# A change to a kernel

A Trainium2 kernel in Tile for eight cores. Each change is traced through the code before it is run; then its result is given, and at the end why.

## The inputs

From the reference program:

~~~python
kernel_name = 'mk_xattn_ffn_d1_seqx_r4_418a57'
~~~

The reference program's inputs, by name, type and shape, before any split over the cores:

~~~text
x: bfloat16 [16, 256, 512]
ctx_2048: bfloat16 [16, 256, 512]
L0_ffn_w_gate: bfloat16 [2048, 512]
L0_ffn_w_up: bfloat16 [2048, 512]
L0_ffn_w_down: bfloat16 [512, 2048]
~~~

## The kernel

This version passes the check below.

~~~python
from contextlib import ExitStack
from concourse import bass, mybir
from concourse.libnrt import (
    PhysicalAddress,
    get_dma_mask_from_physical,
    logical_to_physical_core_id,
)
from concourse.masks import make_identity
AF = mybir.ActivationFunctionType
AL = mybir.AluOpType
AX = mybir.AxisListType
BF = mybir.dt.bfloat16
F32 = mybir.dt.float32
I32 = mybir.dt.int32
POOL = mybir.EngineType.Pool
SP = mybir.EngineType.SP
PE = mybir.EngineType.PE
ACT = mybir.EngineType.Activation
DVE = mybir.EngineType.DVE
D = 512
HEADS = 16
HD = 32
SCALE = HD ** -0.5
EPS = 1e-5
K2_LIMIT = (80.0 / (SCALE * 512.0 ** 0.5)) ** 2
def input_shard_spec():
    a = ("core_a", "core_b", "hbm")
    return {
        "x": (a, None, None),
        "ctx_2048": (a, None, None),
        "L0_ffn_w_gate": (a, None),
        "L0_ffn_w_up": (a, None),
        "L0_ffn_w_down": (None, a),
    }
def kernel(tc, ins, outs):
    nc = tc.nc
    x, ctx = ins["x"], ins["ctx_2048"]
    wg, wu, wd = ins["L0_ffn_w_gate"], ins["L0_ffn_w_up"], ins["L0_ffn_w_down"]
    out = outs[0]
    groups = [list(range(8))]
    with (
        tc.sbuf_pool(name="const", bufs=1) as cp,
        tc.sbuf_pool(name="work", bufs=2) as wp,
        tc.psum_pool(name="small", bufs=2) as ps,
        ExitStack() as opened,
    ):
        xa = cp.tile([128, 2, 2, D], BF, name="xa")
        xs = [xa[:, :, b, :] for b in range(2)]
        cs = [cp.tile([128, 2, D], BF, name=f"cs{b}") for b in range(2)]
        wgs = cp.tile([128, 2, D], BF, name="wgs")
        wus = cp.tile([128, 2, D], BF, name="wus")
        wds = cp.tile([128, 4, 256], BF, name="wds")
        by_hand = tc.manual_schedule(engines={PE, ACT, DVE, POOL, SP})
        by_hand.__enter__()
        nc.scalar.preload_act_table_set("natural_log_exp_and_others")
        nc.sync.dma_start(out=xs[0][:, 0, :], in_=x[0, 0:128, :])
        nc.scalar.dma_start(out=xs[0][:, 1, :], in_=x[0, 128:256, :])
        nc.sync.dma_start(out=cs[0][:, 0, :], in_=ctx[0, 0:128, :])
        nc.sync.dma_start(out=cs[0][:, 1, :], in_=ctx[0, 128:256, :])
        for i in range(2):
            nc.sync.dma_start(out=wgs[:, i, :], in_=wg[i * 128 : (i + 1) * 128, :])
            nc.sync.dma_start(out=wus[:, i, :], in_=wu[i * 128 : (i + 1) * 128, :])
        nc.sync.dma_start(out=xs[1][:], in_=x[1].rearrange("(t p) d -> p t d", p=128))
        nc.sync.dma_start(out=cs[1][:], in_=ctx[1].rearrange("(t p) d -> p t d", p=128))
        ident = cp.tile([128, 128], BF, name="ident")
        make_identity(nc, ident[:])
        eps = cp.tile([128, 2], F32, name="eps")
        nc.gpsimd.memset(eps[:], EPS)
        minus_half = cp.tile([128, 2], F32, name="minus_half")
        nc.gpsimd.memset(minus_half[:], -0.5)
        tri = cp.tile([128, 128], BF, name="tri")
        nc.gpsimd.memset(tri[:], 1.0)
        nc.gpsimd.affine_select(
            out=tri[:], in_=tri[:], pattern=[[1, 128]], compare_op=AL.is_ge,
            fill=0.0, base=0, channel_multiplier=-1,
        )
        qTa = cp.tile([128, 8, 256], BF, name="qTa")
        kTa = cp.tile([128, 8, 256], BF, name="kTa")
        qT = [qTa[:, 4 * b : 4 * b + 4, :] for b in range(2)]
        kT = [kTa[:, 4 * b : 4 * b + 4, :] for b in range(2)]
        kda = cp.tile([128, 3, 8, 256], BF, name="kda")
        vaa = cp.tile([128, 2, 2 * HEADS, HD + 1], BF, name="vaa")
        va = [vaa[:, :, HEADS * b : HEADS * (b + 1), :] for b in range(2)]
        for b in range(2):
            nc.gpsimd.memset(va[b][:, :, :, HD : HD + 1], 1.0)
        early = ExitStack()
        pb = early.enter_context(tc.psum_pool(name="scores", bufs=2))
        pe = early.enter_context(tc.psum_pool(name="early", bufs=1))
        wm = pe.tile([128, 128], F32, name="wm")
        def warm(n):
            for _ in range(n):
                nc.tensor.matmul(wm[:], lhsT=ident[:], rhs=ident[:], start=True, stop=True)
        warm(22)
        def stats(ag, src):
            st = wp.tile([128, 6], F32, name="st", tag="st", bufs=4)
            nc.vector.bn_stats(out=st[:], in_=src)
            nc.vector.bn_aggr(out=ag, in_=st[:])
        def rstd(rs, var):
            n = var.shape[-1]
            nc.gpsimd.tensor_tensor(out=rs, in0=var, in1=eps[:, 0:n], op=AL.add)
            nc.gpsimd.tensor_tensor(out=rs, in0=rs, in1=minus_half[:, 0:n], op=AL.pow)
        def rstd_act(rs, var):
            nc.scalar.activation(out=rs, in_=var, func=AF.Ln, bias=eps[:, 0:1])
            nc.scalar.activation(out=rs, in_=rs, func=AF.Exp, scale=-0.5)
        def normalize(dst, src, ag, rs):
            nc.vector.tensor_scalar(
                out=dst, in0=src, scalar1=ag[:, 0:1], scalar2=rs, op0=AL.subtract, op1=AL.mult
            )
        def transpose(p, src, t):
            for k in range(4):
                nc.tensor.transpose(
                    p[:, k, t * 128 : (t + 1) * 128], src[:, k * 128 : (k + 1) * 128], ident[:]
                )
        xn = [cp.tile([128, 2, D], BF, name=f"xn{b}") for b in range(2)]
        sq0 = [cp.tile([128, 4, 128], BF, name=f"sq0{t}") for t in range(2)]
        sq1 = cp.tile([128, 4, 256], BF, name="sq1")
        k2 = cp.tile([128, 3], F32, name="k2")
        esc = cp.tile([128, 3], F32, name="esc")
        kb = cp.tile([128, 128], BF, name="kb")
        nc.gpsimd.memset(kb[:], 0.0)
        ones = cp.tile([128, 4], BF, name="ones")
        nc.gpsimd.memset(ones[:], 0.0)
        for h in range(4):
            nc.gpsimd.memset(ones[32 * h : 32 * h + 32, h : h + 1], 1.0)
        ag1 = [cp.tile([128, 2, 2], F32, name="ag0"), None]
        rs1 = [cp.tile([128, 2], F32, name=f"rs{b}") for b in range(2)]
        agx = cp.tile([128, 3, 2], F32, name="agx")
        rv = cp.tile([128, 3], F32, name="rv")
        ag1[1] = agx[:, 0:2, :]
        stx = [cp.tile([128, 6], F32, name=f"stx{t}") for t in range(2)]
        def values(b):
            nc.gpsimd.tensor_copy(
                out=va[b][:, :, :, 0:HD],
                in_=cs[b][:].rearrange("p t (h d) -> p t h d", d=HD),
            )
        def pad_keys():
            nc.gpsimd.memset(kda[:].bitcast(F32), 0.0)
            for h in range(1, 4):
                r = slice(32 * h, 32 * h + 32)
                nc.gpsimd.tensor_copy(out=kda[r, h - 1, :, :], in_=kTa[r, :, :])
        mg = [cp.tile([128, 1024], BF, name=f"mg{i}") for i in range(3)]
        eg = [cp.tile([128, 8, 1024], BF, name=f"eg{i}") for i in range(3)]
        def weight_piece(pool, i):
            p = pool.tile([128, 1024], BF, name="tpw", tag="sm")
            for j in range(8):
                if i < 2:
                    src = (wgs, wus)[j // 4][:, i, (j % 4) * 128 : (j % 4 + 1) * 128]
                else:
                    src = wds[:, j % 4, (j // 4) * 128 : (j // 4 + 1) * 128]
                nc.tensor.transpose(p[:, j * 128 : (j + 1) * 128], src, ident[:])
            return p
        x1a = cp.tile([128, 2, 2, D], F32, name="x1a")
        x1 = [x1a[:, c % 2, c // 2, :] for c in range(4)]
        nT = cp.tile([128, 4, 512], BF, name="nT")
        hid = cp.tile([128, 16, 512], BF, name="hid")
        def by_head(ap):
            return ap.rearrange("p (g h d) -> p h g d", h=4, d=HD)
        def scores(pb, c, u):
            b, t = divmod(c, 2)
            st = pb.tile([128, 2, 4, 128], F32, name="stt", tag="sc")
            for s in range(2):
                h, kb = (2 * u + s, 0) if t == 0 else (u, s)
                r = slice(32 * h, 32 * h + 32)
                q = slice(t * 128, t * 128 + 128)
                k = slice(kb * 128, kb * 128 + 128)
                for g in range(4):
                    lhsT, rhs = kT[b][r, g, k], qT[b][r, g, q]
                    nc.tensor.matmul(st[:, s, g, :], lhsT=lhsT, rhs=rhs, start=True, stop=True)
            return st
        def exps(c, st):
            pt = wp.tile([128, 2, 4, 128], BF, name="pt", tag="pt", bufs=4)
            nc.scalar.activation(out=pt[:], in_=st[:], func=AF.Exp, scale=esc[:, min(c, 2) : min(c, 2) + 1])
            return pt
        def mask_dve(ap):
            nc.vector.tensor_tensor(
                out=ap, in0=ap, in1=tri[:].unsqueeze(1).to_broadcast([128, 4, 128]), op=AL.mult
            )
        def mask_pool(ap):
            nc.gpsimd.affine_select(
                out=ap, in_=ap, pattern=[[0, 4], [1, 128]], compare_op=AL.is_ge,
                fill=0.0, base=0, channel_multiplier=-1,
            )
        def masks(c, pt):
            if c % 2 == 0:
                mask_dve(pt[:, 0])
            mask_pool(pt[:, 1])
        def weighted(c, u, pt):
            b, t = divmod(c, 2)
            n = 2 - t
            po = ps.tile([128, n, 4, HD + 1], F32, name="po", tag="sm")
            for s in range(2):
                for g in range(4):
                    h = 2 * u + s if t == 0 else u
                    nc.tensor.matmul(
                        po[:, s * (1 - t), g, :], lhsT=pt[:, s, g, :],
                        rhs=va[b][:, s * t, 4 * g + h, :],
                        start=t == 0 or s == 0, stop=t == 0 or s == 1,
                    )
            return po
        def weighted_t1(c, u, pt):
            b = c // 2
            po = ps.tile([128, 1, 4, HD + 1], F32, name="po", tag="sm")
            for g in range(4):
                for s in range(2):
                    nc.tensor.matmul(
                        po[:, 0, g, :], lhsT=pt[:, s, g, :], rhs=va[b][:, s, 4 * g + u, :],
                        start=s == 0, stop=s == 1,
                    )
            return po
        def divided(c, po):
            n = 2 - c % 2
            rc = wp.tile([128, n, 4], F32, name="rc", tag="rc")
            nc.vector.reciprocal(out=rc[:], in_=po[:, :, :, HD])
            o = wp.tile([128, n, 4, HD], F32, name="o", tag="o", bufs=4)
            nc.vector.tensor_tensor(
                out=o[:], in0=po[:, :, :, 0:HD],
                in1=rc[:].unsqueeze(3).to_broadcast([128, n, 4, HD]), op=AL.mult,
            )
            return o
        def add_input(c, u, o, eng):
            b, t = divmod(c, 2)
            n = 2 - t
            h0 = 2 * u if t == 0 else u
            eng.tensor_tensor(
                out=by_head(x1[c][:])[:, h0 : h0 + n], in0=by_head(xs[b][:, t, :])[:, h0 : h0 + n],
                in1=o[:], op=AL.add,
            )
        def attended(c, u, po, eng):
            add_input(c, u, divided(c, po), eng)
        def ln2_out(c, ag, rs):
            xn2 = wp.tile([128, D], BF, name="xn2", tag="xn2")
            normalize(xn2[:], x1[c][:], ag, rs)
            return xn2
        def ln2_transpose(c, xn2, pool=ps):
            p = pool.tile([128, 4, 128], BF, name="tp2", tag="sm")
            transpose(p, xn2, 0)
            return p
        def group_matmuls(pool, c0, n, j0, nh, gu=None):
            q = slice(c0, c0 + n)
            if gu is None:
                gu = pool.tile([128, 2, nh, n], F32, name="gu", tag="gu")
            for hh in range(nh):
                i, r = divmod(j0 + hh, 8)
                for w in range(2):
                    for k in range(4):
                        nc.tensor.matmul(
                            gu[:, w, hh, :],
                            lhsT=eg[i][:, r, w * 512 + k * 128 : w * 512 + (k + 1) * 128],
                            rhs=nT[:, k, q], start=k == 0, stop=k == 3,
                        )
            return gu
        def consume(gu, c0, n, j0, nh, spare=False):
            q = slice(c0, c0 + n)
            th = wp.tile([128, nh, n], F32, name="th", tag="th", bufs=4)
            nc.scalar.activation(out=th[:], in_=gu[:, 0], func=AF.Tanh, scale=0.5)
            if spare:
                p = wp.tile([128, nh, n], F32, name="p", tag="p", bufs=4)
                nc.scalar.copy(out=p[:], in_=gu[:, 1])
            t2 = wp.tile([128, nh, n], F32, name="t2", tag="t2", bufs=4)
            nc.vector.scalar_tensor_tensor(
                out=t2[:], in0=th[:], scalar=1.0, in1=gu[:, 0], op0=AL.add, op1=AL.mult
            )
            o = hid[:, j0 : j0 + nh, q]
            if spare:
                nc.gpsimd.tensor_tensor(out=o, in0=t2[:], in1=p[:], op=AL.mult)
            else:
                nc.vector.tensor_tensor(out=o, in0=t2[:], in1=gu[:, 1], op=AL.mult)
        def group(pool, c0, n, j0, nh, spare=False):
            consume(group_matmuls(pool, c0, n, j0, nh), c0, n, j0, nh, spare)
        def attend_with_row_max(bg, t, h):
            n = 128 * (t + 1)
            s = late.tile([128, 256], F32, name="s", tag="sc")
            if h == 0:
                rows, keys = slice(0, HD), kTa[0:HD, bass.ds(bg, 1), 0:n]
            else:
                rows, keys = slice(0, 128), kda[:, h - 1, bass.ds(bg, 1), 0:n]
            nc.tensor.matmul(
                s[:, 0:n], lhsT=qTa[rows, bass.ds(bg, 1), t * 128 : (t + 1) * 128],
                rhs=keys, start=True, stop=True,
            )
            sm = wp.tile([128, 256], F32, name="sm_", tag="sm_")
            nc.vector.tensor_copy(out=sm[:, 0:n], in_=s[:, 0:n])
            nc.gpsimd.affine_select(
                out=sm[:, n - 128 : n], in_=sm[:, n - 128 : n], pattern=[[-1, 128]],
                compare_op=AL.is_ge, fill=-3.0e38, base=0, channel_multiplier=1,
            )
            m = wp.tile([128, 1], F32, name="m", tag="m")
            nc.vector.tensor_reduce(out=m[:], in_=sm[:, 0:n], axis=AX.X, op=AL.max)
            nc.vector.tensor_scalar(
                out=sm[:, 0:n], in0=sm[:, 0:n], scalar1=m[:], scalar2=None, op0=AL.subtract
            )
            e = wp.tile([128, 256], BF, name="e", tag="e")
            z = wp.tile([128, 1], F32, name="z", tag="z")
            nc.scalar.activation(
                out=e[:, 0:n], in_=sm[:, 0:n], func=AF.Exp, scale=SCALE, accum_out=z[:]
            )
            nc.vector.reciprocal(out=z[:], in_=z[:])
            et = ps.tile([128, 2, 128], BF, name="et", tag="sm")
            for j in range(t + 1):
                nc.tensor.transpose(et[:, j, :], e[:, j * 128 : (j + 1) * 128], ident[:])
            es = wp.tile([128, 2, 128], BF, name="es", tag="es")
            nc.vector.tensor_copy(out=es[:, 0 : t + 1, :], in_=et[:, 0 : t + 1, :])
            po = ps.tile([128, HD], F32, name="po2", tag="sm")
            for j in range(t + 1):
                nc.tensor.matmul(
                    po[:], lhsT=es[:, j, :], rhs=vaa[:, j, bass.ds(4 * bg + h, 1), 0:HD],
                    start=j == 0, stop=j == t,
                )
            hs = bass.ds(bg * 128 + h * HD, HD)
            nc.vector.scalar_tensor_tensor(
                out=x1a[:].rearrange("p t b d -> p t (b d)")[:, t, hs], in0=po[:], scalar=z[:],
                in1=xa[:].rearrange("p t b d -> p t (b d)")[:, t, hs], op0=AL.mult, op1=AL.add,
            )
        def second_layernorm(b, t):
            rows = x1a[:, t, bass.ds(b, 1), :].rearrange("p b d -> p (b d)")
            ag = wp.tile([128, 2], F32, name="agl", tag="agl")
            rs = wp.tile([128, 1], F32, name="rsl", tag="rsl")
            stats(ag[:], rows)
            rstd(rs[:], ag[:, 1:2])
            xn2 = wp.tile([128, D], BF, name="xn2", tag="xn2")
            normalize(xn2[:], rows, ag, rs[:])
            tp = ln2_transpose(0, xn2)
            nc.vector.tensor_copy(out=nT[:, :, bass.ds(b * 256 + t * 128, 128)], in_=tp[:])
        def hidden_again(r, i):
            gu = late.tile([128, 2, 512], F32, name="gu_", tag="sc")
            for w in range(2):
                for k in range(4):
                    nc.tensor.matmul(
                        gu[:, w, :],
                        lhsT=eg[i][:, bass.ds(r, 1), w * 512 + k * 128 : w * 512 + (k + 1) * 128],
                        rhs=nT[:, k, :], start=k == 0, stop=k == 3,
                    )
            th = wp.tile([128, 512], F32, name="th2", tag="th2")
            nc.scalar.activation(out=th[:], in_=gu[:, 0], func=AF.Tanh, scale=0.5)
            nc.vector.scalar_tensor_tensor(
                out=th[:], in0=th[:], scalar=1.0, in1=gu[:, 0], op0=AL.add, op1=AL.mult
            )
            nc.vector.tensor_tensor(
                out=hid[:, bass.ds(i * 8 + r, 1), :], in0=th[:], in1=gu[:, 1], op=AL.mult
            )
        def key_scale(i, sqs, other):
            n = len(sqs)
            n2 = ps.tile([128, n, 4], F32, name="n2", tag="sm")
            for j, ap in enumerate(sqs):
                nc.tensor.matmul(n2[:, j, :], lhsT=ap, rhs=ones[:], start=True, stop=True)
            nc.vector.tensor_reduce(
                out=k2[:, i : i + 1], in_=n2[:].rearrange("p n h -> p (n h)"), axis=AX.X, op=AL.max
            )
            nc.vector.tensor_scalar(
                out=esc[:, i : i + 1], in0=k2[:, i : i + 1], scalar1=K2_LIMIT, scalar2=other,
                op0=AL.is_le, op1=AL.mult,
            )
        def beyond():
            km = wp.tile([128, 1], F32, name="km", tag="km")
            nc.vector.tensor_reduce(out=km[:], in_=k2[:], axis=AX.X, op=AL.max)
            nc.vector.tensor_scalar(
                out=kb[:, 0:1], in0=km[:], scalar1=K2_LIMIT, scalar2=0.0, op0=AL.is_gt, op1=AL.add
            )
            yield
            fp = ps.tile([128, 128], BF, name="fp", tag="sm")
            nc.tensor.transpose(fp[:], kb[:], ident[:])
            fl = wp.tile([1, 1], F32, name="fl", tag="fl")
            nc.vector.tensor_reduce(out=fl[:], in_=fp[0:1, :], axis=AX.X, op=AL.max)
            nc.vector.tensor_copy(out=fi[:], in_=fl[:])
            yield
        def spread(i):
            cc.remote_dma_broadcast_einops(
                eg[i][:], mg[i][:], remote_sem=cc.sems[i], repeat="R p f -> S p R f"
            )
        fi = cp.tile([1, 1], I32, name="fi")
        ag2 = [agx[:, 2, :]] + [cp.tile([128, 2], F32, name=f"ag2{c}") for c in range(1, 4)]
        rs2 = [cp.tile([128, 1], F32, name=f"rs2{c}") for c in range(4)]
        st2 = [cp.tile([128, 2, 6], F32, name=f"st2{c}") for c in range(4)]
        def part_stats(c, u):
            nc.vector.bn_stats(
                out=st2[c][:, u, :],
                in_=x1[c][:].rearrange("p (g w) -> p g w", g=4)[:, :, 64 * u : 64 * u + 64],
            )
        def second_norm(c, root=rstd):
            nc.vector.bn_aggr(out=ag2[c][:], in_=st2[c][:])
            root(rs2[c][:], ag2[c][:, 1:2])
            return ln2_out(c, ag2[c], rs2[c][:])
        def normed_columns(c, xn2, pool=ps):
            tp = ln2_transpose(c, xn2, pool)
            nc.vector.tensor_copy(out=nT[:, :, c * 128 : (c + 1) * 128], in_=tp[:])
        def tile_transposed(pool, src):
            p = pool.tile([128, 4, 128], BF, name="tp1", tag="sm")
            transpose(p, src, 0)
            return p
        def normed_input(b, t):
            rs = rs1[0] if b == 0 else rv
            normalize(xn[b][:, t, :], xs[b][:, t, :], ag1[b][:, t, :], rs[:, t : t + 1])
        def input_stats(t):
            nc.vector.bn_stats(out=stx[t][:], in_=xs[1][:, t, :])
        half = [slice(0, 128), slice(128, 256)]
        by_cc = tc.collective(replica_groups=groups, shared_outs=[e[:] for e in eg], sems=3)
        cc = by_cc.__enter__()
        values(0)
        pk = tile_transposed(pe, cs[0][:, 0, :])
        warm(6)
        for t in range(2):
            stats(ag1[0][:, t, :], xs[0][:, t, :])
            rstd_act(rs1[0][:, t : t + 1], ag1[0][:, t, 1:2])
            if t == 0:
                nc.scalar.copy(out=kT[0][:, :, half[0]], in_=pk[:])
        normed_input(0, 0)
        pq = tile_transposed(ps, xn[0][:, 0, :])
        pk1 = tile_transposed(pe, cs[0][:, 1, :])
        nc.scalar.activation(out=sq0[0][:], in_=kT[0][:, :, half[0]], func=AF.Square)
        nc.scalar.copy(out=kT[0][:, :, half[1]], in_=pk1[:])
        nc.vector.tensor_copy(out=qT[0][:, :, half[0]], in_=pq[:])
        normed_input(0, 1)
        w0 = weight_piece(ps, 0)
        key_scale(0, [sq0[0][:, g, :] for g in range(4)], SCALE)
        nc.vector.tensor_copy(out=mg[0][:], in_=w0[:])
        st0 = scores(pb, 0, 0)
        p00 = exps(0, st0)
        nc.gpsimd.tensor_tensor(
            out=sq0[1][:], in0=kT[0][:, :, half[1]], in1=kT[0][:, :, half[1]], op=AL.mult
        )
        spread(0)
        st1 = scores(pb, 0, 1)
        p01 = exps(0, st1)
        pq = tile_transposed(ps, xn[0][:, 1, :])
        nc.vector.tensor_copy(out=qT[0][:, :, half[1]], in_=pq[:])
        key_scale(1, [sq0[1][:, g, :] for g in range(4)], esc[:, 0:1])
        warm(6)
        nc.gpsimd.memset(wds[0:1, 0, 0:2], 0.0)
        nc.sync.dma_start(out=wds[:], in_=wd[:, :].rearrange("(t p) h -> p t h", p=128))
        mask_dve(p00[:, 0])
        mask_pool(p00[:, 1])
        input_stats(0)
        stA = scores(pb, 1, 0)
        p10 = exps(1, stA)
        po = weighted(0, 0, p00)
        stB = scores(pb, 1, 1)
        p11 = exps(1, stB)
        mask_dve(p01[:, 0])
        mask_pool(p01[:, 1])
        o0 = divided(0, po)
        po = weighted(0, 1, p01)
        warm(5)
        mask_pool(p10[:, 1])
        add_input(0, 0, o0, nc.gpsimd)
        o1 = divided(0, po)
        add_input(0, 1, o1, nc.vector)
        stC = scores(pb, 1, 2)
        p12 = exps(1, stC)
        warm(5)
        stD = scores(pb, 1, 3)
        po0 = weighted_t1(1, 0, p10)
        mask_pool(p11[:, 1])
        part_stats(0, 0)
        part_stats(0, 1)
        nc.vector.bn_aggr(out=ag2[0][:], in_=st2[0][:])
        rstd_act(rv[:, 2:3], agx[:, 2, 1:2])
        p13 = exps(1, stD)
        nc.scalar.preload_act_table_set("exp_and_others")
        warm(8)
        po1 = weighted_t1(1, 1, p11)
        w1 = weight_piece(pe, 1)
        warm(3)
        o10 = divided(1, po0)
        xn2 = ln2_out(0, ag2[0], rv[:, 2:3])
        o11 = divided(1, po1)
        normed_columns(0, xn2)
        input_stats(1)
        mask_pool(p12[:, 1])
        mask_pool(p13[:, 1])
        add_input(1, 0, o10, nc.gpsimd)
        add_input(1, 1, o11, nc.gpsimd)
        po2 = weighted_t1(1, 2, p12)
        o12 = divided(1, po2)
        add_input(1, 2, o12, nc.gpsimd)
        po3 = weighted_t1(1, 3, p13)
        o13 = divided(1, po3)
        add_input(1, 3, o13, nc.vector)
        part_stats(1, 0)
        part_stats(1, 1)
        nc.vector.bn_aggr(out=ag2[1][:], in_=st2[1][:])
        rstd(rs2[1][:], ag2[1][:, 1:2])
        nc.vector.tensor_copy(out=mg[1][:], in_=w1[:])
        for t in range(2):
            nc.vector.bn_aggr(out=agx[:, t, :], in_=stx[t][:])
        spread(1)
        rstd(rv[:, 0:2], agx[:, 0:2, 1])
        early.close()
        lg = opened.enter_context(tc.psum_pool(name="gu", bufs=4))
        late = opened.enter_context(tc.psum_pool(name="late", bufs=1))
        for i in range(2):
            cc.wait_inc(cc.sems[i], 16, acquire=[eg[i][:]])
        rest = (
            [(0, 128, j, 2) for j in (0, 2, 4, 6)]
            + [(128, 128, j, 2) for j in (0, 2, 4, 6)]
            + [(0, 256, j, 1) for j in range(8, 16)]
            + [(256, 128, j, 2) for j in (0, 2, 4, 6)]
            + [(384, 128, j, 2) for j in (0, 2, 4, 6)]
            + [(256, 256, j, 1) for j in range(8, 16)]
        )
        rest.reverse()
        pending = []
        def matmuls():
            g = rest.pop()
            pending.append((group_matmuls(lg, *g), *g))
        def finish(spare=True):
            consume(*pending.pop(0), spare)
        def one_group(spare=True):
            matmuls()
            finish(spare)
        one_group()
        matmuls()
        xn2 = ln2_out(1, ag2[1], rs2[1][:])
        finish()
        one_group()
        pk = ps.tile([128, 4, 256], BF, name="tp", tag="sm")
        for t in range(2):
            transpose(pk, cs[1][:, t, :], t)
        normed_columns(1, xn2)
        matmuls()
        nc.scalar.copy(out=kT[1][:, :, :], in_=pk[:])
        for t in range(2):
            normed_input(1, t)
        finish()
        nc.scalar.activation(out=sq1[:], in_=kT[1][:, :, :], func=AF.Square)
        values(1)
        matmuls()
        pq = ps.tile([128, 4, 256], BF, name="tp", tag="sm")
        for t in range(2):
            transpose(pq, xn[1][:, t, :], t)
        nc.vector.tensor_copy(out=qT[1][:, :, :], in_=pq[:])
        key_scale(2, [sq1[:, g, h] for g in range(4) for h in half], SCALE)
        finish()
        one_group()
        units = [(2, 0), (2, 1), (3, 0), (3, 1), (3, 2), (3, 3)]
        pts, pos = {}, {}
        for n in range(len(units) + 3):
            if 0 <= n - 1 < len(units):
                masks(units[n - 1][0], pts[n - 1])
            if 0 <= n - 3:
                c, u = units[n - 3]
                attended(c, u, pos[n - 3], nc.vector)
                if c == 2:
                    part_stats(2, u)
                elif u % 2:
                    part_stats(3, u // 2)
                if (c, u) == (2, 1):
                    xn2 = second_norm(2)
                if (c, u) == (3, 2):
                    normed_columns(2, xn2)
            if n < len(units):
                pts[n] = exps(units[n][0], scores(late, *units[n]))
            one_group()
            if 0 <= n - 2 < len(units):
                c, u = units[n - 2]
                pos[n - 2] = weighted(c, u, pts[n - 2]) if c == 2 else weighted_t1(c, u, pts[n - 2])
        nc.vector.bn_aggr(out=ag2[3][:], in_=st2[3][:])
        rstd(rs2[3][:], ag2[3][:, 1:2])
        one_group()
        matmuls()
        xn2 = ln2_out(3, ag2[3], rs2[3][:])
        finish()
        one_group(False)
        w2 = weight_piece(ps, 2)
        nc.scalar.mul(out=mg[2][:], in_=w2[:], mul=0.5)
        matmuls()
        normed_columns(3, xn2)
        finish(False)
        spread(2)
        cc.wait_inc(cc.sems[2], 16, acquire=[eg[2][:]])
        by_cc.__exit__(None, None, None)
        while len(rest) > 8:
            one_group(False)
        for _ in range(3):
            one_group(False)
        matmuls()
        flagged = beyond()
        next(flagged)
        finish(False)
        matmuls()
        next(flagged)
        finish(False)
        while rest:
            matmuls()
            if len(pending) > 3:
                finish(False)
        flag = nc.values_load(fi[0:1, 0:1], min_val=0, max_val=1)
        with tc.If(flag):
            pad_keys()
            with tc.For_i(0, 8) as bg:
                for t in range(2):
                    for h in range(4):
                        attend_with_row_max(bg, t, h)
            with tc.For_i(0, 2) as b:
                for t in range(2):
                    second_layernorm(b, t)
            with tc.For_i(0, 8) as r:
                for i in range(2):
                    hidden_again(r, i)
            for gu, c0, n, j0, nh in pending:
                group_matmuls(lg, c0, n, j0, nh, gu)
        while pending:
            finish(False)
        o4 = out[:, :, :].rearrange("(r b) (t p) d -> p r (b t) d", p=128, b=2)
        pieces = [(0, 0, D), (1, 0, D), (2, 0, D), (3, 0, 256), (3, 256, D)]
        ys = [cp.tile([128, hi - lo], BF, name=f"ys{n}") for n, (_, lo, hi) in enumerate(pieces)]
        gs = [cp.tile([128, 7, hi - lo], BF, name=f"gs{n}") for n, (_, lo, hi) in enumerate(pieces)]
        with tc.collective(
            replica_groups=groups, shared_outs=[g[:] for g in gs], sems=len(pieces)
        ) as cc:
            for n, (c, lo, hi) in enumerate(pieces):
                py = ps.tile([128, hi - lo], F32, name="py", tag="sm")
                for j in range(16):
                    i, r = divmod(j, 8)
                    nc.tensor.matmul(
                        py[:], lhsT=hid[:, j, c * 128 : (c + 1) * 128],
                        rhs=eg[2][:, r, i * 512 + lo : i * 512 + hi], start=j == 0, stop=j == 15,
                    )
                nc.vector.tensor_tensor(out=ys[n][:], in0=py[:], in1=x1[c][:, lo:hi], op=AL.add)
                for arm in tc.SwitchCoreId([POOL, SP], n=128):
                    me = arm.logical % 8
                    root = logical_to_physical_core_id(arm.logical - me, arm.node_id_4)
                    if me == 0:
                        cc.wait_entry_barrier(synchronizes=[gs[n][:]])
                        landed = sum(
                            bin(
                                get_dma_mask_from_physical(
                                    logical_to_physical_core_id(arm.logical + r, arm.node_id_4), root
                                )
                            ).count("1")
                            for r in range(1, 8)
                        )
                        cc.wait_inc(cc.sems[n], landed, acquire=[gs[n][:]])
                        nc.sync.dma_start(out=o4[:, 0, c, lo:hi], in_=ys[n][:])
                        nc.sync.dma_start(out=o4[:, 1:8, c, lo:hi], in_=gs[n][:])
                    else:
                        pa = PhysicalAddress.from_phys(root, node_id=arm.node_id_4)
                        cc.remote_dma(
                            gs[n][:, me - 1, :], ys[n][:], remote_sem=cc.sems[n],
                            pid=pa.pnc, routing_id=pa.rid,
                            dma_engine_mask=get_dma_mask_from_physical(arm.pa.phys, root),
                        )
        by_hand.__exit__(None, None, None)
~~~

## The check

Each version is built for the chip and then run in the instruction-level simulator with its race detector on. The run must end, and the outputs must be finite and agree with the reference within bounds. A version can fail by a data race, a semaphore race, a deadlock, NaN or inf, wrong values, a read of memory that it has not written, or a refusal by the build. The simulator fills memory that was never written with NaN and refuses most reads of bytes that still belong to an earlier tile. Tile gives a tile its slot at its first write; tiles of one tag take their slots in the order in which the code first writes them, while other ready work may be reordered; a deadlock over slots is found when the kernel is built.

## Change 1, to the kernel above

~~~diff
--- before.py
+++ after.py
@@ -78,7 +78,7 @@
         kTa = cp.tile([128, 8, 256], BF, name="kTa")
         qT = [qTa[:, 4 * b : 4 * b + 4, :] for b in range(2)]
         kT = [kTa[:, 4 * b : 4 * b + 4, :] for b in range(2)]
-        kda = cp.tile([128, 3, 8, 256], BF, name="kda")
+        kda = cp.tile([128, 4, 8, 256], BF, name="kda")
         vaa = cp.tile([128, 2, 2 * HEADS, HD + 1], BF, name="vaa")
         va = [vaa[:, :, HEADS * b : HEADS * (b + 1), :] for b in range(2)]
         for b in range(2):
@@ -135,9 +135,9 @@
             )
         def pad_keys():
             nc.gpsimd.memset(kda[:].bitcast(F32), 0.0)
-            for h in range(1, 4):
+            for h in range(4):
                 r = slice(32 * h, 32 * h + 32)
-                nc.gpsimd.tensor_copy(out=kda[r, h - 1, :, :], in_=kTa[r, :, :])
+                nc.gpsimd.tensor_copy(out=kda[r, h, :, :], in_=kTa[r, :, :])
         mg = [cp.tile([128, 1024], BF, name=f"mg{i}") for i in range(3)]
         eg = [cp.tile([128, 8, 1024], BF, name=f"eg{i}") for i in range(3)]
         def weight_piece(pool, i):
@@ -153,19 +153,18 @@
         x1 = [x1a[:, c % 2, c // 2, :] for c in range(4)]
         nT = cp.tile([128, 4, 512], BF, name="nT")
         hid = cp.tile([128, 16, 512], BF, name="hid")
-        def by_head(ap):
-            return ap.rearrange("p (g h d) -> p h g d", h=4, d=HD)
         def scores(pb, c, u):
             b, t = divmod(c, 2)
             st = pb.tile([128, 2, 4, 128], F32, name="stt", tag="sc")
             for s in range(2):
-                h, kb = (2 * u + s, 0) if t == 0 else (u, s)
-                r = slice(32 * h, 32 * h + 32)
+                g, kb = (2 * u + s, 0) if t == 0 else (u, s)
                 q = slice(t * 128, t * 128 + 128)
                 k = slice(kb * 128, kb * 128 + 128)
-                for g in range(4):
-                    lhsT, rhs = kT[b][r, g, k], qT[b][r, g, q]
-                    nc.tensor.matmul(st[:, s, g, :], lhsT=lhsT, rhs=rhs, start=True, stop=True)
+                for h in range(4):
+                    r = slice(32 * h, 32 * h + 32)
+                    nc.tensor.matmul(
+                        st[:, s, h, :], lhsT=kT[b][r, g, k], rhs=qT[b][r, g, q], start=True, stop=True
+                    )
             return st
         def exps(c, st):
             pt = wp.tile([128, 2, 4, 128], BF, name="pt", tag="pt", bufs=4)
@@ -188,23 +187,13 @@
             b, t = divmod(c, 2)
             n = 2 - t
             po = ps.tile([128, n, 4, HD + 1], F32, name="po", tag="sm")
-            for s in range(2):
-                for g in range(4):
-                    h = 2 * u + s if t == 0 else u
+            for h in range(4):
+                for s in range(2):
+                    g = 2 * u + s if t == 0 else u
                     nc.tensor.matmul(
-                        po[:, s * (1 - t), g, :], lhsT=pt[:, s, g, :],
+                        po[:, s * (1 - t), h, :], lhsT=pt[:, s, h, :],
                         rhs=va[b][:, s * t, 4 * g + h, :],
                         start=t == 0 or s == 0, stop=t == 0 or s == 1,
-                    )
-            return po
-        def weighted_t1(c, u, pt):
-            b = c // 2
-            po = ps.tile([128, 1, 4, HD + 1], F32, name="po", tag="sm")
-            for g in range(4):
-                for s in range(2):
-                    nc.tensor.matmul(
-                        po[:, 0, g, :], lhsT=pt[:, s, g, :], rhs=va[b][:, s, 4 * g + u, :],
-                        start=s == 0, stop=s == 1,
                     )
             return po
         def divided(c, po):
@@ -219,11 +208,11 @@
             return o
         def add_input(c, u, o, eng):
             b, t = divmod(c, 2)
-            n = 2 - t
-            h0 = 2 * u if t == 0 else u
+            w = 128 * (2 - t)
+            cols = slice(u * w, (u + 1) * w)
             eng.tensor_tensor(
-                out=by_head(x1[c][:])[:, h0 : h0 + n], in0=by_head(xs[b][:, t, :])[:, h0 : h0 + n],
-                in1=o[:], op=AL.add,
+                out=x1[c][:, cols], in0=xs[b][:, t, cols],
+                in1=o[:].rearrange("p n h d -> p (n h d)"), op=AL.add,
             )
         def attended(c, u, po, eng):
             add_input(c, u, divided(c, po), eng)
@@ -267,15 +256,12 @@
                 nc.vector.tensor_tensor(out=o, in0=t2[:], in1=gu[:, 1], op=AL.mult)
         def group(pool, c0, n, j0, nh, spare=False):
             consume(group_matmuls(pool, c0, n, j0, nh), c0, n, j0, nh, spare)
-        def attend_with_row_max(bg, t, h):
+        def attend_with_row_max(bg, h, t):
             n = 128 * (t + 1)
             s = late.tile([128, 256], F32, name="s", tag="sc")
-            if h == 0:
-                rows, keys = slice(0, HD), kTa[0:HD, bass.ds(bg, 1), 0:n]
-            else:
-                rows, keys = slice(0, 128), kda[:, h - 1, bass.ds(bg, 1), 0:n]
+            keys = kda[:].rearrange("p h b k -> p (h b) k")[:, bass.ds(8 * h + bg, 1), 0:n]
             nc.tensor.matmul(
-                s[:, 0:n], lhsT=qTa[rows, bass.ds(bg, 1), t * 128 : (t + 1) * 128],
+                s[:, 0:n], lhsT=qTa[:, bass.ds(bg, 1), t * 128 : (t + 1) * 128],
                 rhs=keys, start=True, stop=True,
             )
             sm = wp.tile([128, 256], F32, name="sm_", tag="sm_")
@@ -374,7 +360,7 @@
         def part_stats(c, u):
             nc.vector.bn_stats(
                 out=st2[c][:, u, :],
-                in_=x1[c][:].rearrange("p (g w) -> p g w", g=4)[:, :, 64 * u : 64 * u + 64],
+                in_=x1[c][:, 256 * u : 256 * u + 256],
             )
         def second_norm(c, root=rstd):
             nc.vector.bn_aggr(out=ag2[c][:], in_=st2[c][:])
@@ -448,7 +434,7 @@
         p12 = exps(1, stC)
         warm(5)
         stD = scores(pb, 1, 3)
-        po0 = weighted_t1(1, 0, p10)
+        po0 = weighted(1, 0, p10)
         mask_pool(p11[:, 1])
         part_stats(0, 0)
         part_stats(0, 1)
@@ -457,7 +443,7 @@
         p13 = exps(1, stD)
         nc.scalar.preload_act_table_set("exp_and_others")
         warm(8)
-        po1 = weighted_t1(1, 1, p11)
+        po1 = weighted(1, 1, p11)
         w1 = weight_piece(pe, 1)
         warm(3)
         o10 = divided(1, po0)
@@ -469,10 +455,10 @@
         mask_pool(p13[:, 1])
         add_input(1, 0, o10, nc.gpsimd)
         add_input(1, 1, o11, nc.gpsimd)
-        po2 = weighted_t1(1, 2, p12)
+        po2 = weighted(1, 2, p12)
         o12 = divided(1, po2)
         add_input(1, 2, o12, nc.gpsimd)
-        po3 = weighted_t1(1, 3, p13)
+        po3 = weighted(1, 3, p13)
         o13 = divided(1, po3)
         add_input(1, 3, o13, nc.vector)
         part_stats(1, 0)
@@ -552,7 +538,7 @@
             one_group()
             if 0 <= n - 2 < len(units):
                 c, u = units[n - 2]
-                pos[n - 2] = weighted(c, u, pts[n - 2]) if c == 2 else weighted_t1(c, u, pts[n - 2])
+                pos[n - 2] = weighted(c, u, pts[n - 2])
         nc.vector.bn_aggr(out=ag2[3][:], in_=st2[3][:])
         rstd(rs2[3][:], ag2[3][:, 1:2])
         one_group()
@@ -586,10 +572,10 @@
         flag = nc.values_load(fi[0:1, 0:1], min_val=0, max_val=1)
         with tc.If(flag):
             pad_keys()
-            with tc.For_i(0, 8) as bg:
-                for t in range(2):
-                    for h in range(4):
-                        attend_with_row_max(bg, t, h)
+            with tc.For_i(0, 4) as h:
+                with tc.For_i(0, 8) as bg:
+                    for t in range(2):
+                        attend_with_row_max(bg, h, t)
             with tc.For_i(0, 2) as b:
                 for t in range(2):
                     second_layernorm(b, t)
~~~

### Trace

1. The hunks, in order.
- `kda` grows from `[128, 3, 8, 256]` to `[128, 4, 8, 256]` BF: 12288 to 16384 bytes per partition.
- `pad_keys` copies all four 32-row strips, into index `h` instead of `h - 1`.
- `by_head` goes. `scores` exchanges the roles of `g` and `h`: a bank of `st` (tag `sc`) now holds one group `g` and four heads `h`.
- `weighted` takes over `weighted_t1`; `po` (tag `sm`) is indexed by `h`.
- `add_input` writes contiguous columns of `x1[c]`.
- `attend_with_row_max` takes `(bg, h, t)` and always uses padded keys, at index `8 * h + bg`.
- `part_stats` reads `256 * u : 256 * u + 256`.
- The `weighted_t1` calls become `weighted`; the loop in `tc.If` becomes a `For_i` over `h` around one over `bg`.
No semaphore or wait is edited by hand.

2. Space. The `const` tiles total about 169 KB: `eg` 49152, `gs` 28672, `hid` 16384, `kda` 16384, `x1a` 8192, `mg` 6144, and the rest. The `work` tags add about 35 KB: `pt` 8192, `th`, `p`, `t2`, `o` and `th2` 4096 each, and smaller ones. That is near 205 KB of about 208 KiB. More than 5 KiB remains, so the 4096 bytes of growth show no overflow.

3. Does the new `pad_keys` leave any byte of `kda` unwritten? `memset(kda[:].bitcast(F32), 0.0)` covers the whole tile, then strips 0:32, 32:64, 64:96 and 96:128 go to indices 0 to 3. Each copy stays on its own partitions. With `8 * h + bg`, the first trip reads row 0, a middle one (h=2, bg=3) row 19, the last row 31, out of 32 rows. Padding zeroes the other heads' rows, so the K=128 product equals the K=32 one. `hs` and `4 * bg + h` keep their meaning. Every reader is covered by the memset and the four copies.

4. The head mapping. Head number is `4 * g + h`, with columns `128 * g + 32 * h`. For t=0, u=1, s=0: `g = 2`, `po[:, 0, h, :]` uses `va` index 8 + h, and `add_input` has `w = 256`, columns 256:512, which are groups 2 and 3. For t=1, u=3: `w = 128`, columns 384:512, group 3. `o` flattened as `(n h d)` runs in the same order. The values match.

5. `weighted` and accumulation. At t=1, `start` is true at s=0 and `stop` at s=1, with `s` innermost. Each `h` finishes its two matmuls before the next `h` clears the bank's bits. The Trainium skill's PSUM page says that a `first_mm` clears bits and not data, so finished sums survive. At t=0 every matmul is alone. All have K=128, so they use the full array and no row tiles. This place is sound.

6. `part_stats`. For c=0 it follows both `add_input` calls. In the units loop, c=2 with `u` reads columns 256u to 256u+256, just written by that `u`. For c=3, u=1 reads 0:256 after u=0 and 1 wrote 0:128 and 128:256; u=3 reads 256:512. Nothing is read before it is written.

7. `scores`, the changed matmul order. `st` is `[128, 2, 4, 128]` F32: each `s` is 4 × 128 × 4 = 2048 bytes, exactly one bank. For `scores(pb, 0, 0)` at s=0: `g = 0`, `kb = 0`, `q = 0:128`, `k = 0:128`.
- h=0: operands at partitions 0:32, row tile 0, output `st[:, 0, 0, :]`, bytes 0 to 511 of bank 0.
- h=1: partitions 32:64, row tile 32, bytes 512 to 1023 of the same bank.
- h=2: row tile 64, bytes 1024 to 1535.
- h=3: row tile 96, bytes 1536 to 2047.
At s=1 the same four row tiles write bank 1. The middle call `scores(pb, 1, 2)` has `g = 2` for both `s` and repeats the pattern; so does the last, `scores(late, 3, 3)`.

8. In the old order, did one bank get different row tiles? There `h` was fixed by `s` and `r` was constant over the inner `for g in range(4)`. Bank 0 got four writes from one strip, and for t=0 bank 1 got the next strip. So row tiles that could overlap went to different banks, and t=1 used a single strip in both.

9. Are the new writes ordered by anything? Between h=0 and h=1 both are K=32 matmuls on PE, with different row groups and disjoint columns of one bank, on all 128 output partitions. There is no data dependence between them. The Trainium skill's TensorE page says that matmuls on distinct row groups run concurrently, starting about 4 ns apart, while 128 columns take over 50 ns even warm. PE issue order therefore does not separate them.

10. Does disjointness of columns save them? The Trainium skill's PSUM page says that different row tiles may not access one bank at the same time and that software must order them. Two such writes into one bank × quadrant raise a collision at 4 or more fp32 columns per matmul; here each has 128. Tile's same-bank tracking gives two TensorE instructions queue order only, and its stated exception is exactly writes from different row tiles into one bank. The printed code puts no wait between the four matmuls, and `by_hand` keeps them adjacent.

11. Remaining places. `exps` reads the whole `st` after all writes, so ACT against PE is ordered. `masks` still masks both halves for t=0 and `pt[:, 1]` for t=1, which remains the diagonal key block. The rare branch's matmuls are now all K=128 and meet no row-tile question.

12. Weighing. The mapping, space and statistics agree. The one fault is in `scores`: four row tiles share each bank of `st`, unordered, from the first call before any output exists. The forecast is a PSUM bank conflict reported as a race at `scores(pb, 0, 0)`. What remains doubtful is only whether the checker reports overlapping row tiles.

Verdict before the run: it fails with a data race (chance of passing: 7 in 100).

### Result

The version failed with a data race.

~~~text
concourse.bass_interp.WorkerRaceCondition: Worker process crashed during simulation: 1 (exit code 1), 2 (exit code 1), 3 (exit code 1), 4 (exit code 1), 5 (exit code 1), 6 (exit code 1), 7 (exit code 1), 8 (exit code 1)
Worker 1 raised bass_rust.PsumBankConflict: PSUM bank conflict (core 0): PE WRITE(stt_270) and the earlier PE WRITE(stt_270) both use PSUM bank 2, partitions 0-31, and nothing orders them: the earlier instruction is PE instruction #106 and engine PE is only synchronized with PE instructions through #72. PSUM collision: two Tensor Engine matmuls from different row tiles (stationary operands at SBUF partitions 0 and 32, tiling mode 32x128) write the same PSUM bank quadrant (partitions 0-127 and 0-127) without ordering. The PE array runs different row tiles of one tiling mode concurrently; on trn [cut]
Prior Instruction I-271 :  PE Matmult out=[dt.float32@stt_270_set:[[1024, 128], [1, 128]]] in=[dt.bfloat16@qTa_134_set:[[2048, 32], [1, 128]], dt.bfloat16@kTa_135_set:[[2048, 32], [1, 128]]] start_tensor_calc=True stop_tensor_calc=True tile_size=(32, 128) tile_position=(0, 0) ldweights=False  layer=timed_kernel
Current Instruction I-272 :  PE Matmult out=[dt.float32@stt_270_set+128:[[1024, 128], [1, 128]]] in=[dt.bfloat16@qTa_134_set+65536:[[2048, 32], [1, 128]], dt.bfloat16@kTa_135_set+65536:[[2048, 32], [1, 128]]] start_tensor_calc=True stop_tensor_calc=True tile_size=(32, 128) tile_position=(32, 0) ldweights=False  layer=timed_kernel
Prior Instruction Traceback:
File "kernel.py", line 402, in kernel
st0 = scores(pb, 0, 0)
File "kernel.py", line 165, in scores
nc.tensor.matmul(
~~~

## Trying a fix

Steps 7, 9 and 10 found it. `stt_270` is `st` of `scores(pb, 0, 0)`; I-271 and I-272 are h=0 and h=1, row tiles 0 and 32, both in bank 2. Matmuls over zero-padded keys (K=128) remove row tiles but keep a group's four heads together.

~~~diff
--- before.py
+++ after.py
@@ -134,9 +134,11 @@
                 in_=cs[b][:].rearrange("p t (h d) -> p t h d", d=HD),
             )
-        def pad_keys():
-            nc.gpsimd.memset(kda[:].bitcast(F32), 0.0)
+        nc.gpsimd.memset(kda[:].bitcast(F32), 0.0)
+        def pad_keys(b, keys):
             for h in range(4):
                 r = slice(32 * h, 32 * h + 32)
-                nc.gpsimd.tensor_copy(out=kda[r, h, :, :], in_=kTa[r, :, :])
+                nc.vector.tensor_copy(
+                    out=kda[r, h, 4 * b : 4 * b + 4, keys], in_=kT[b][r, :, keys]
+                )
         mg = [cp.tile([128, 1024], BF, name=f"mg{i}") for i in range(3)]
         eg = [cp.tile([128, 8, 1024], BF, name=f"eg{i}") for i in range(3)]
@@ -162,7 +164,7 @@
                 k = slice(kb * 128, kb * 128 + 128)
                 for h in range(4):
-                    r = slice(32 * h, 32 * h + 32)
                     nc.tensor.matmul(
-                        st[:, s, h, :], lhsT=kT[b][r, g, k], rhs=qT[b][r, g, q], start=True, stop=True
+                        st[:, s, h, :], lhsT=kda[:, h, 4 * b + g, k], rhs=qT[b][:, g, q],
+                        start=True, stop=True,
                     )
             return st
@@ -396,4 +398,5 @@
         nc.scalar.copy(out=kT[0][:, :, half[1]], in_=pk1[:])
         nc.vector.tensor_copy(out=qT[0][:, :, half[0]], in_=pq[:])
+        pad_keys(0, half[0])
         normed_input(0, 1)
         w0 = weight_piece(ps, 0)
@@ -410,4 +413,5 @@
         pq = tile_transposed(ps, xn[0][:, 1, :])
         nc.vector.tensor_copy(out=qT[0][:, :, half[1]], in_=pq[:])
+        pad_keys(0, half[1])
         key_scale(1, [sq0[1][:, g, :] for g in range(4)], esc[:, 0:1])
         warm(6)
@@ -515,4 +519,5 @@
             transpose(pq, xn[1][:, t, :], t)
         nc.vector.tensor_copy(out=qT[1][:, :, :], in_=pq[:])
+        pad_keys(1, slice(0, 256))
         key_scale(2, [sq1[:, g, h] for g in range(4) for h in half], SCALE)
         finish()
@@ -572,5 +577,4 @@
         flag = nc.values_load(fi[0:1, 0:1], min_val=0, max_val=1)
         with tc.If(flag):
-            pad_keys()
             with tc.For_i(0, 4) as h:
                 with tc.For_i(0, 8) as bg:
~~~

Every score matmul now uses the full array, so queue order suffices within a bank. Zero rows of `kda` cancel the other heads' rows of `qT`. Each half is padded before its first score, and no tile is added. The rare branch reads the same finished `kda`. The remaining risk is a fault hidden behind the first one, in the new `weighted` or the nested loops; the mapping counted in the trace makes that small. Chance of passing: 88 in 100.

The patched version passed the check.

The run confirms that full-array score matmuls remove the bank conflict and that the values agree with the reference; the patched version was not run on a chip. The patch cures the fault and adds no ordering between row tiles. It gives up the overlap of K=32 row tiles, and makes the padding of `kda` unconditional, with DVE copies before the scores. Whether the check entered the rare branch is not shown.

## Why change 1 failed

The rule comes from the message and the PSUM page: different row tiles of one tiling mode run concurrently and may not write one bank quadrant without ordering; disjoint columns do not help. The original kernel had the same bank layout but was protected by `h` being fixed per `s`, so each bank of `st` took one strip.

The fault is not the simulator's alone: the PSUM page gives error 1004, measured for such writes at 4 or more fp32 columns, and these have 128. On a chip: not run.

The trace in hindsight. The forecast was right. Steps 7 to 10 decided it, and they hold. The result settles the doubt left in step 12, whether the checker reports overlapping row tiles: it does, at the very call named. Step 2's conclusion that the tiles fit is borne out, since the kernel was built and reached simulation. The failing version reached no comparison of values. The patched version did and passed, which supports the mapping of steps 4 to 6 on the path that ran; for the rare branch of step 3 no run shows that it was entered.

To carry over. When a change reorders matmuls with K below 128, list for each PSUM bank and each quadrant of its output partitions the start partitions of the stationary operands: two different row tiles of one tiling mode that write one bank quadrant with nothing to order them can collide, even at disjoint columns.
